# A change to a kernel

A Trainium2 kernel in raw Bass. Each change is traced through the code before it is run; then its result is given, and at the end why.

## The inputs

From the reference program:

~~~python
kernel_name = 'mk_conv_preact_d4_conv_nchw64_8cda5f'
~~~

The reference program's inputs, by name, type and shape:

~~~text
x: float32 [16, 64, 32, 32]
L0_conv_weight: float32 [64, 32, 32, 64, 3, 3]
L0_conv_bias: float32 [64, 32, 32]
L0_conv_gamma: float32 [64]
L0_conv_beta: float32 [64]
L1_conv_offset_w: float32 [18, 64, 3, 3]
L1_conv_offset_b: float32 [18]
L1_conv_mod_w: float32 [9, 64, 3, 3]
L1_conv_mod_b: float32 [9]
L1_conv_reg_w: float32 [64, 64, 3, 3]
L2_conv_w1: float32 [1, 2, 7, 7]
L2_conv_wg: float32 [1, 1, 7, 7]
L2_conv_bg: float32 [1]
L2_conv_wb: float32 [1, 1, 7, 7]
L2_conv_bb: float32 [1]
L3_conv_in_proj_weight: float32 [3, 64, 32, 32, 4]
L3_conv_in_proj_bias: float32 [3, 64, 32, 32, 4]
L3_conv_hid_proj_weight: float32 [4, 65536, 4]
L3_conv_hid_proj_bias: float32 [4, 65536]
L3_conv_out_proj_weight: float32 [4, 65536]
L3_conv_out_proj_bias: float32 [65536]
~~~

## The kernel

This version passes the check below. Parts that the changes do not touch are left out, as marked.

~~~python
import concourse.bass as bass
from concourse import mybir
from contextlib import ExitStack
F32 = mybir.dt.float32
I32 = mybir.dt.int32
U32 = mybir.dt.uint32
ALU = mybir.AluOpType
ACT = mybir.ActivationFunctionType
AX = mybir.AxisListType
B, C, H, W = 16, 64, 32, 32
P = 128
HALF = H * W // 2
RH = H // 2
WP = W + 2
TAPS = 9
GN_EPS = 1e-5
class Chain:
    def __init__(self, eng, sem, base=0):
        self.eng, self.sem, self.n = eng, sem, base
    def __call__(self, ins):
        self.n = self.n + 1
        ins.then_inc(self.sem, 1)
        self.eng.wait_ge(self.sem, self.n)
def group_norm_vector(nc, dve, link, x, t, s, row_stats=None, turn=1):
    if row_stats is None:
# ... lines 26 to 30 left out
        last = nc.vector.bn_aggr(t["mv"][:, b, :], row_stats[:, b, :])
# ... lines 32 to 45 left out
def join_groups_tensor(nc, pe, matrix, mean, n, t, s, turn=1):
    pe.wait_ge(s["row_stats"], turn)
    nc.tensor.matmul(t["ps"][:, 0:n], matrix, mean, start=True, stop=True).then_inc(s["joined_mean"], 1)
    pe.wait_ge(s["spread"], turn)
    nc.tensor.matmul(t["ps"][:, B:B + n], matrix, t["dev"][:, 0:n], start=True, stop=True).then_inc(s["joined_var"], 1)
def join_groups_scalar(nc, act, n, t, s, turn=1):
    act.wait_ge(s["var_eps"], turn)
    nc.scalar.activation(t["sd"][:, 0:n], t["var"][:, 0:n], ACT.Sqrt).then_inc(s["deviation"], 1)
STAT_SEMS = ["row_stats", "joined_mean", "spread", "joined_var", "var_eps", "deviation"]
def stat_buffers(nc, ctx, tag, ps=None):
    def sb(name, cols):
        return ctx.enter_context(nc.sbuf_tensor(f"{tag}_{name}", cols, F32))
    t = {"st": sb("st", [P, B, 6]), "mv": sb("mv", [P, B, 2])}
    for name in ("mean", "dev", "var", "sd", "scale", "shift"):
        t[name] = sb(name, [P, B])
    t["ps"] = ctx.enter_context(nc.psum_tensor(f"{tag}_ps", [P, 2 * B], F32)) if ps is None else ps
    return t
def layer0(nc, xt, d, row_stats, tables, gs):
    NQ, PX = 4, 8
    RING = 4
    G, QUAD = 4, 32
    PAIR = 2
    PARTS = 4
    CELLS = WP * WP
    grid = [t[0:TAPS * CELLS].rearrange("(k y x) c -> k y x c", y=WP, x=WP) for t in tables]
    with ExitStack() as ctx:
        def sb(name, shape):
            return ctx.enter_context(nc.sbuf_tensor(name, shape, F32))
        def sem(name):
            return ctx.enter_context(nc.semaphore(name))
        gn = stat_buffers(nc, ctx, "gn0")
        zero = sb("zero0", [WP, 2 * C])
        xh = sb("xh", [P, RH + 2, WP, B])
        win_a = sb("win_a", [P, 2, 2, 3, WP, B])
        win_b = sb("win_b", [P, 2, 2, W, B])
        ring = sb("ring", [P, RING, G, TAPS, PAIR * C])
        bias = sb("bias0", [P, HALF])
        gnmat = sb("gnmat0", [P, P])
        sums = sb("sums0", [P, 2, W // G, P])
        acc = [ctx.enter_context(nc.psum_tensor(f"acc0_{i}", [P, 2, NQ, PAIR * C], F32)) for i in range(2)]
        turn = ctx.enter_context(nc.psum_tensor("turn0", [P, W, QUAD], F32))
# ... lines 87 to 97 left out
        part = lambda i: slice(i * B // PARTS, (i + 1) * B // PARTS)
        @block.sync
        def _(sp):
            for i in range(PARTS):
                sp.dma_start(xt[:, part(i)], d["x"][:, part(i)]).then_inc(x_in[i], 16)
            for name, tile in (("gnmat", gnmat), ("bias0", bias), ("ident", ident)):
                sp.dma_start(tile[:], d[name][:]).then_inc(consts_in, 16)
            for q in range(NQ):
                sp.dma_start(ring[:, q], d["w0"][0, q]).then_inc(w_in[q], 16)
            with sp.Fori(1, RH) as r:
                for q in range(NQ):
                    sp.wait_ge(w_used, r * NQ + (q - NQ + 1))
                    sp.dma_start(ring[:, q], d["w0"][r, q]).then_inc(w_in[q], 16)
        @block.gpsimd
        def _(pool):
            nc.gpsimd.memset(xh[:], 0.0).then_inc(border_done, 1)
            nc.gpsimd.memset(zero[:], 0.0).then_inc(zero_ready, 1)
            pool.wait_ge(zero_ready, 1)
            blank = zero[:].rearrange("e (o c) -> e o c", o=1).to_broadcast([WP, TAPS, 2 * C])
            for u in range(2):
                for e in (0, H, H + 1):
                    pool.dma_start(grid[u][:, e].rearrange("k x c -> x k c"), blank).then_inc(border_out, 16)
                pool.dma_start(tables[u][TAPS * CELLS:TAPS * CELLS + 1], zero[0:1]).then_inc(border_out, 16)
            pool.wait_ge(border_out, 128)
            for u in range(2):
                for e in (0, WP - 1):
                    pool.dma_start(grid[u][:, :, e].rearrange("k y c -> y k c"), blank).then_inc(border_out, 16)
            pool.wait_ge(border_out, 192)
        @block.scalar
        def _(act):
            join_groups_scalar(nc, act, B, gn, gs)
            act.wait_ge(norm_done, 1)
            act.wait_ge(border_done, 1)
            xv = xh[:].rearrange("p r w b -> p b r w")
            for b in range(0, B, 2):
                last = nc.scalar.activation(xv[:, b, 1:RH + 1, 1:W + 1],
                                            xt[:, b, :].rearrange("p (r w) -> p r w", w=W), ACT.Identity,
                                            bias=gn["shift"][:, b:b + 1], scale=gn["scale"][:, b:b + 1])
            last.then_inc(xh_ready, 1)
            def windows(r, u, first):
                if first:
                    act.wait_ge(xh_ready, 4)
                else:
                    act.wait_ge(w_used, NQ * r - NQ)
                    act.sem_inc(slot_free, 1)
                for h in range(2):
                    src = xh[h * C:(h + 1) * C]
                    nc.scalar.activation(win_b[0:C, u, h], src[:, bass.ds(r, 1), 2:WP].rearrange("p r w b -> p (r w) b"),
                                         ACT.Copy).then_inc(win_b_ready, 1)
                    nc.scalar.activation(win_b[C:P, u, h], src[:, bass.ds(r + 1, 1), 2:WP].rearrange("p r w b -> p (r w) b"),
                                         ACT.Copy).then_inc(win_b_ready, 1)
            def copy(r, u, first):
                act.wait_ge(w_used, NQ * r + NQ)
                if not first:
                    act.wait_ge(turned, r - 1)
                for n in range(2):
                    nc.scalar.activation(sums[:, u, :, n * C:(n + 1) * C], acc[u][:, n].rearrange("p s (k o) -> p (s k) o", k=PAIR), ACT.Copy).then_inc(copied, 1)
            windows(0, 0, True)
            windows(1, 1, True)
            copy(0, 0, True)
            windows(2, 0, False)
            copy(1, 1, True)
            windows(3, 1, False)
            with act.Fori(1, RH // 2 - 1) as rr:
                copy(rr * 2, 0, False)
                windows(rr * 2 + 2, 0, False)
                copy(rr * 2 + 1, 1, False)
                windows(rr * 2 + 3, 1, False)
            copy(RH - 2, 0, False)
            copy(RH - 1, 1, False)
        @block.vector
        def _(dve):
# ... lines 170 to 185 left out
            dve.wait_ge(xh_ready, 2)
            nc.vector.tensor_copy(xh[0:C, RH + 1], xh[C:P, 1]).then_inc(xh_ready, 1)
            nc.vector.tensor_copy(xh[C:P, 0], xh[0:C, RH]).then_inc(xh_ready, 1)
            dve.wait_ge(xh_ready, 4)
            def windows(r, u, first):
                if not first:
                    dve.wait_ge(w_used, NQ * r - NQ)
                for h in range(2):
                    src = xh[h * C:(h + 1) * C]
                    nc.vector.tensor_copy(win_a[0:C, u, h], src[:, bass.ds(r, 3)]).then_inc(win_a_ready, 1)
                    nc.vector.tensor_copy(win_a[C:P, u, h, :, 0:WP - 1], src[:, bass.ds(r, 3), 1:WP]).then_inc(win_a_ready, 1)
            def store(r, u):
                dve.wait_ge(turned, r + 1)
# ... lines 199 to 217 left out
        def _(pe):
            pe.wait_ge(consts_in, 48)
            join_groups_tensor(nc, pe, gnmat[:], gn["mv"][:, :, 0], B, gn, gs)
            def turn_row(r, u, first):
                pe.wait_ge(copied, 2 * r + 2)
                if not first:
                    pe.wait_ge(row_stored, r)
                for n in range(W // G):
                    last = nc.tensor.transpose(turn[:, n * G:(n + 1) * G].rearrange("p g b -> p (g b)"), sums[:, u, n], ident[:])
                last.then_inc(turned, 1)
            def row(r, u, known):
                pe.wait_ge(win_b_ready, 4 * r + 4)
                if known is None or known >= 2:
                    pe.wait_ge(copied, 2 * r - 2)
                pe.wait_ge(win_a_ready, 4 * r + 4)
                for q in range(NQ):
                    pe.wait_ge(w_in[q], 16 * r + 16)
                    wt = ring[:, q]
                    for m in range(4):
                        for h in range(2):
                            for g in range(G):
                                j = q * PX + g * PAIR
                                pair = win_a[:, u, h, m, j:j + PAIR] if m < 3 else win_b[:, u, h, j:j + PAIR]
                                nc.tensor.matmul(acc[u][g * QUAD:(g + 1) * QUAD, h, q], pair.rearrange("p j b -> p (j b)"),
                                                 wt[:, g, 4 * h + m], start=(q == 0 and m == 0), stop=False)
                    for h in range(2):
                        for g in range(G):
                            j = q * PX + g * PAIR + 2 - h
                            last = nc.tensor.matmul(acc[u][g * QUAD:(g + 1) * QUAD, h, q],
                                                    win_a[h * C:(h + 1) * C, u, h, 2, j:j + PAIR].rearrange("p j b -> p (j b)"),
                                                    wt[h * C:(h + 1) * C, g, 8], start=False, stop=(q == NQ - 1))
                    last.then_inc(w_used, 1)
                    if q == 0 and known != 0:
                        turn_row(r - 1, 1 - u, known == 1)
            pe.wait_ge(acc_clear, 2)
            row(0, 0, 0)
            row(1, 1, 1)
            with pe.Fori(1, RH // 2) as rr:
                for u in range(2):
                    row(rr * 2 + u, u, None)
            turn_row(RH - 1, 1, False)
ENTRY = 4 * C
NT = H * W // P
def layer1(nc, xt, d, row_stats, tables, gs):
    SLOTS = NT
    LANE = 32
    CELLS = WP * WP
    JS, CHUNKS, ZS, COPIES = 4, 3, 4, 12
    WIDE = TAPS * 2 * C // CHUNKS
    PIECES = RH * 3
    FIRST, PARTS = 2, 4
    grid = [t[0:TAPS * CELLS].rearrange("(k y x) c -> k y x c", y=WP, x=WP) for t in tables]
    with ExitStack() as ctx:
        def sb(name, shape, dt=F32):
            return ctx.enter_context(nc.sbuf_tensor(name + "_1", shape, dt))
        def pb(name, shape):
            return ctx.enter_context(nc.psum_tensor(name + "_1", shape, F32))
        def sem(name):
            return ctx.enter_context(nc.semaphore(name + "_1"))
        p_stat = pb("p_stat", [P, HALF])
        gn = stat_buffers(nc, ctx, "gn1", p_stat[:, 0:2 * B])
# ... lines 279 to 284 left out
        pairs = [sb(f"pairs{u}", [P, RH, W]) for u in range(2)]
        zt = [sb(f"zt{u}", [P, JS, TAPS, 2, C]) for u in range(2)]
        gath = sb("gath", [P, SLOTS, TAPS, 4, C])
        yt = [sb(f"yt{u}", [P, 4, 2, C]) for u in range(2)]
        wconv = sb("wconv", [P, 2, P]); parts = sb("parts", [P, 3, NT, W]); fold = sb("fold", [P, NT, W]); obias = sb("obias", [P, 1]); wz = sb("wz", [P, TAPS * 2 * C])
# ... lines 290 to 292 left out
        low = sb("low", [P, NT, 18]); over = sb("over", [P, NT, 18])
# ... lines 294 to 296 left out
        p_conv = pb("p_conv", [P, 2, HALF])
        p_z = [pb(f"p_z{n}", [P, WIDE]) for n in range(ZS)]
# ... lines 299 to 302 left out
        added = sem("added"); own_rest = sem("own_rest"); slot_free = sem("slot_free");
        pad_clear = sem("pad_clear"); pad_ready = sem("pad_ready"); conv_done = sem("conv_done"); conv_taken = sem("conv_taken")
        folded = sem("folded"); z_done = sem("z_done"); z_taken = sem("z_taken"); table_out = [sem(f"table_out{u}") for u in range(2)]
        off_ready = sem("off_ready"); gate_ready = sem("gate_ready"); coords_ready = sem("coords_ready")
        gath_in = [sem(f"gath_in{s}") for s in range(SLOTS)]
        wts_ready = sem("wts_ready"); weighted = sem("weighted"); halved = sem("halved"); joined = sem("joined"); summed = sem("summed")
        y_done = sem("y_done"); y_added = sem("y_added")
        block = ctx.enter_context(nc.Block())
        xr = gath[:].rearrange("p s k n c -> p (s k n c)")[:, 0:B * HALF].rearrange("p (b x) -> p b x", b=B)
        cuts = [0, FIRST] + [i * B // PARTS for i in range(1, PARTS + 1)]
        def over_batches(eng, main):
            main(0, 0, True)
            with eng.Fori(1, B // 2) as rr:
                main(rr * 2 - 1, 1, True)
                main(rr * 2, 0, True)
            main(B - 1, 1, False)
        def known(b):
            return isinstance(b, int)
        @block.sync
        def _(sp):
            for name, tile in (("bnmat", bnmat), ("affine0", affine), ("gnmat", gnmat)):
                sp.dma_start(tile[:], d[name][:]).then_inc(bn_in, 16)
            for i in range(PARTS + 1):
                sp.dma_start(xr[:, cuts[i]:cuts[i + 1]], d["x"][:, cuts[i]:cuts[i + 1]]).then_inc(x_in[i], 16)
            for name, tile in (("wconv", wconv), ("wz", wz), ("ident", ident), ("base", base), ("obias", obias),
                               ("place_of", place_of)):
                sp.dma_start(tile[:], d[name][:]).then_inc(consts_in, 16)
            def prep(b, u):
                if not known(b):
                    sp.wait_ge(weighted, b * NT - NT)
                for J in range(JS):
                    sp.wait_ge(z_taken, b * (JS * CHUNKS) + CHUNKS * (J + 1))
                    for r in range(4):
                        y0 = 1 + 2 * (4 * J + r)
                        mine = zt[u][r * W:(r + 1) * W, J]
                        column = grid[u][:, :, 1:1 + W].rearrange("k y x c -> y x k c")
                        sp.dma_start(column[y0], mine.rearrange("x k q c -> x k (q c)")).then_inc(table_out[u], 16)
                        sp.dma_start(column[y0 + 1][:, :, 0:C], mine[:, :, 1]).then_inc(table_out[u], 16)
                        sp.dma_start(column[y0 - 1][:, :, C:2 * C], mine[:, :, 0]).then_inc(table_out[u], 16)
            def main(b, u, left):
                if left:
                    prep(b + 1, 1 - u)
            prep(0, 0)
            over_batches(sp, main)
            for u in range(2):
                sp.wait_ge(table_out[u], 16 * PIECES * (B // 2))
        @block.gpsimd
        def _(pool):
            for tile in (parts, *sides):
                nc.gpsimd.memset(tile[:], 0.0).then_inc(pad_clear, 1)
            def main(b, u, left):
                pool.wait_ge(coords_ready, b + 1)
                if known(b):
                    pool.wait_ge(table_out[u], 16 * PIECES * (b // 2 + 1))
                elif u == 0:
                    pool.wait_ge(table_out[u], b * (8 * PIECES) + 16 * PIECES)
                else:
                    pool.wait_ge(table_out[u], (b + 1) * (8 * PIECES))
                for t in range(NT):
                    if not (known(b) and b == 0):
                        pool.wait_ge(summed, b * NT + (t + 1 - SLOTS))
                        pool.sem_inc(slot_free, 1)
                    for k in range(TAPS):
                        nc.gpsimd.indirect_dma_start(
                            out=gath[:, t % SLOTS, k].rearrange("p n c -> p (n c)"), out_offset=None, in_=tables[u],
                            in_offset=bass.IndirectOffsetOnAxis(ap=idx[u][:, t, k:k + 1], axis=0),
                        ).then_inc(gath_in[t % SLOTS], 16)
            over_batches(pool, main)
        @block.scalar
        def _(act):
            def relu(b):
                nc.scalar.activation(xt[:, b, :], xt[:, b, :], ACT.Relu, bias=fused[:, 1:2], scale=fused[:, 0:1]).then_inc(relu_done, 1)
# ... lines 375 to 381 left out
            def pads(b, u):
                if not known(b):
                    act.wait_ge(z_done, b * (JS * CHUNKS) - JS * CHUNKS)
                for h in range(2):
                    half = slice(h * C, (h + 1) * C)
                    src = xt[half, bass.ds(b, 1), :].rearrange("p o (j q w) -> p q (o j) w", q=2, w=W)
                    affine = {"bias": gn["shift"][half, bass.ds(b, 1)], "scale": gn["scale"][half, bass.ds(b, 1)]}
                    js = slice(h * (RH // 2), (h + 1) * (RH // 2))
                    nc.scalar.activation(sides[u][0:C, :, js, 1:W], src[:, :, :, 0:W - 1], ACT.Identity, **affine).then_inc(pad_ready, 1)
                    nc.scalar.activation(sides[u][C:P, :, js, 0:W - 1], src[:, :, :, 1:W], ACT.Identity, **affine).then_inc(pad_ready, 1)
                    for q in range(2):
                        nc.scalar.activation(pairs[u][q * C:(q + 1) * C, js], src[:, q], ACT.Identity, **affine).then_inc(pad_ready, 1)
            def take_conv(b):
                act.wait_ge(conv_done, b + 1)
                if known(b) and b == 0:
                    act.wait_ge(consts_in, 96)
                else:
                    act.wait_ge(folded, b)
                for g in range(3):
                    lane = slice(g * LANE, (g + 1) * LANE)
                    for r in range(4):
                        row = r + g - 1
                        first, i = (1 if row < 0 else 0), row % 4
                        count = NT - 1 if row in (-1, 4) else NT
                        src = p_conv[lane, i % 2].rearrange("n (i e w) -> n i e w", e=2, w=W)[:, row // 4 + first:row // 4 + first + count, i // 2]
                        dst = parts[r * LANE:(r + 1) * LANE, g, first:first + count]
                        if g == 1:
                            nc.scalar.activation(dst, src, ACT.Identity, bias=obias[lane, 0:1]).then_inc(conv_taken, 1)
                        else:
                            nc.scalar.activation(dst, src, ACT.Copy).then_inc(conv_taken, 1)
            def take_z(b, u):
                if not known(b):
                    act.wait_ge(table_out[u], b * (8 * PIECES) if u == 0 else (b - 1) * (8 * PIECES))
                for i in range(JS * CHUNKS):
                    J, m = i // CHUNKS, i % CHUNKS
                    act.wait_ge(z_done, b * (JS * CHUNKS) + (i + 1))
                    nc.scalar.activation(zt[u][:, J, 3 * m:3 * m + 3].rearrange("p k q c -> p (k q c)"), p_z[i % ZS][:], ACT.Copy).then_inc(z_taken, 1)
            def open_gates(b):
                act.wait_ge(off_ready, b + 1)
                nc.scalar.activation(gate[:], off[:, :, 18:27], ACT.Sigmoid).then_inc(gate_ready, 1)
            def main(b, u, left):
                if left:
                    pads(b + 1, 1 - u)
                    take_conv(b + 1)
                    take_z(b + 1, 1 - u)
                    open_gates(b + 1)
# ... lines 428 to 437 left out
        def _(dve):
# ... lines 439 to 443 left out
            link(nc.vector.tensor_tensor(fused[:, 1:2], bn["mean"][:, 0:1], fused[:, 0:1], ALU.mult))
            nc.vector.tensor_tensor(fused[:, 1:2], affine[:, 1:2], fused[:, 1:2], ALU.subtract).then_inc(bn_ready, 1)
            def add_input(b):
                if b in cuts:
# ... lines 448 to 450 left out
            def input_stats(b):
                dve.wait_ge(added, b + 1)
                return nc.vector.bn_stats(gn["st"][:, b, :], xt[:, b, :])
# ... lines 454 to 472 left out
            PLACE, STEPS = 10, 13
            tt, ts = nc.vector.tensor_tensor, nc.vector.tensor_scalar
            def place(b, u):
# ... lines 476 to 481 left out
                dve.wait_ge(off_ready, b + 1)
                step(tt(pos[:], off[:, :, 0:18], base[:], ALU.add))
                step(ts(pos[:], pos[:], -1.0, float(H), ALU.max, ALU.min))
                step(nc.vector.tensor_copy(posi[:], pos[:]))
                step(nc.vector.tensor_copy(low[:], posi[:]))
                step(tt(over[:], low[:], pos[:], ALU.is_gt))
                step(tt(low[:], low[:], over[:], ALU.subtract))
                step(tt(frac[:], pos[:], low[:], ALU.subtract))
                step(ts(rest[:], frac[:], -1.0, 1.0, ALU.mult, ALU.add))
                step(nc.vector.scalar_tensor_tensor(out=flat[:], in0=low[:, :, 0::2], scalar=float(WP), in1=low[:, :, 1::2],
                                                    op0=ALU.mult, op1=ALU.add))
                tt(idx[u][:], flat[:], place_of[:], ALU.add).then_inc(coords_ready, 1)
            def weigh(b):
                step = Chain(dve, own_dve, b * STEPS + (start + PLACE))
                dve.wait_ge(gate_ready, b + 1)
                step(ts(gate[:], gate[:], 2.0, None, ALU.mult))
                step(tt(rowg[:, 0], rest[:, :, 0::2], gate[:], ALU.mult))
                step(tt(rowg[:, 1], frac[:, :, 0::2], gate[:], ALU.mult))
                for n in range(4):
                    last = tt(p_wts.rearrange("p t (k n) -> p t k n", n=4)[:, :, :, n], rowg[:, n % 2],
                              (frac if n // 2 else rest)[:, :, 1::2], ALU.mult)
                last.then_inc(wts_ready, 1)
                dve.wait_ge(wts_ready, b + 1)
            def close(b):
                mine = xt[:, bass.ds(b, 1), :].rearrange("p o x -> p (o x)")
                dve.wait_ge(y_done, b + 1)
                tt(mine, mine, p_y[:], ALU.add).then_inc(y_added, 1)
                dve.wait_ge(y_added, b + 1)
                nc.vector.bn_stats(row_stats[:, bass.ds(b, 1), :].rearrange("p o s -> p (o s)"), mine)
            def main(b, u, left):
                weigh(b)
                for t in range(NT):
                    if t == 3:
                        if not (known(b) and b == 0):
                            close(b - 1)
                        if left:
                            place(b + 1, 1 - u)
                    dve.wait_ge(gath_in[t % SLOTS], b * (16 * TAPS) + 16 * TAPS)
                    g = gath[:, t % SLOTS].rearrange("p k n c -> p (k n) c")
                    w = p_wts[:, t].rearrange("p (m o) -> p m o", o=1).to_broadcast([P, 4 * TAPS, C])
                    tt(g, g, w, ALU.mult).then_inc(weighted, 1)
                    dve.wait_ge(weighted, b * NT + (t + 1))
                    g = gath[:, t % SLOTS].rearrange("p k (s r) c -> p k s (r c)", s=2)
                    tt(g[:, :, 0], g[:, :, 0], g[:, :, 1], ALU.add).then_inc(halved, 1)
                    dve.wait_ge(halved, b * NT + (t + 1))
                    g = gath[:, t % SLOTS]
                    tt(g[:, :, 0], g[:, :, 0], g[:, :, 1], ALU.add).then_inc(joined, 1)
                    dve.wait_ge(joined, b * NT + (t + 1))
                    nc.vector.tensor_reduce(yt[u][:, t % 4, t // 4], g[:, :, 0].rearrange("p k c -> p c k"), AX.X, ALU.add).then_inc(summed, 1)
            place(0, 0)
# ... lines 532 to 535 left out
        def _(pe):
            pe.wait_ge(bn_in, 48)
            join_groups_tensor(nc, pe, bnmat[:], bn["mv"][:, 0, 0:1], 1, bn, gs, 2)
            join_groups_tensor(nc, pe, gnmat[:], gn["mv"][:, 0:FIRST, 0], FIRST, gn, gs, 3)
            pe.wait_ge(consts_in, 96)
            def convolve(b, u):
                pe.wait_ge(pad_ready, b * 8 + 8)
                if not (known(b) and b == 0):
                    pe.wait_ge(conv_taken, b * COPIES)
                for q in range(2):
                    nc.tensor.matmul(p_conv[:, q], wconv[:, 0], sides[u][:, q].rearrange("p j w -> p (j w)"), start=True, stop=False)
                    part = slice(q * C, (q + 1) * C)
                    last = nc.tensor.matmul(p_conv[:, q], wconv[part, 1], pairs[u][part].rearrange("p j w -> p (j w)"), start=False, stop=True)
                last.then_inc(conv_done, 1)
            def multiply(b, u, chunks):
                for i in chunks:
                    J, m = i // CHUNKS, i % CHUNKS
                    if not (known(b) and b == 0 and i < ZS):
                        pe.wait_ge(z_taken, b * (JS * CHUNKS) + (i + 1 - ZS))
                    nc.tensor.matmul(p_z[i % ZS][:], pairs[u][:, 4 * J:4 * J + 4].rearrange("p j w -> p (j w)"),
                                     wz[:, m * WIDE:(m + 1) * WIDE], start=True, stop=True).then_inc(z_done, 1)
            def turn_result(b, u):
                if not (known(b) and b == 0):
                    pe.wait_ge(y_added, b)
                pe.wait_ge(summed, b * NT + NT)
                for q in range(4):
                    last = nc.tensor.transpose(p_y[:, q * P:(q + 1) * P], yt[u][:, q].rearrange("p h c -> p (h c)"), ident[:])
                last.then_inc(y_done, 1)
            def main(b, u, left):
                if left:
                    convolve(b + 1, 1 - u)
                if not (known(b) and b == 0):
                    turn_result(b - 1, 1 - u)
                if left:
                    multiply(b + 1, 1 - u, range(JS * CHUNKS))
            convolve(0, 0)
            multiply(0, 0, range(JS * CHUNKS))
            join_groups_tensor(nc, pe, gnmat[:], gn_rest["mv"][:, :, 0], B - FIRST, gn_rest, gs, 4)
            over_batches(pe, main)
            turn_result(B - 1, 1)
MAP_K, REACH = 7, 3
THRESHOLD = 0.8
def layer2(nc, xt, d, early, row_stats, resid, saved, gs):
    N = B * H * W
    with ExitStack() as ctx:
        def sb(name, shape, dt=F32):
            return ctx.enter_context(nc.sbuf_tensor(name + "_2", shape, dt))
        def pb(name, shape):
            return ctx.enter_context(nc.psum_tensor(name + "_2", shape, F32))
        def sem(name):
            return ctx.enter_context(nc.semaphore(name + "_2"))
# ... lines 587 to 615 left out
        def _(sp):
            for name, tile in (("gnmat", gnmat), ("bnmat", bnmat), ("ident", ident), ("band", band), ("mbias", mbias)):
                sp.dma_start(tile[:], d[name][:]).then_inc(consts_in, 16)
            tiles, early_in = early
            for name, tile in tiles.items():
                sp.dma_start(tile[:], d[name][:]).then_inc(early_in, 16)
            rows = resid[:, 0:C * H * W].rearrange("b (c h x) -> b h c x", h=2, x=HALF)
            for b in range(B):
                sp.wait_ge(batch_done, b + 1)
                for h in range(2):
                    sp.dma_start(rows[b, h], xt[h * C:(h + 1) * C, b]).then_inc(saved, 16)
            sp.dma_start(resid[:, C * H * W:C * H * W + 2].rearrange("b (o l) -> o b l", o=1), xt[0:1, :, 0:2]).then_inc(saved, 16)
        @block.gpsimd
        def _(pool):
            nc.gpsimd.memset(pooled[:], 0.0).then_inc(zeroed, 1)
            nc.gpsimd.memset(attn[:], 0.0).then_inc(zeroed, 1)
            nc.gpsimd.memset(ones[:], 1.0).then_inc(zeroed, 1)
            for b in range(B):
                u = b % 2
                pool.wait_ge(affine_ready, b + 1)
                nc.gpsimd.tensor_tensor(upper[u][:], upper[u][:], maskc[:, b], ALU.mult).then_inc(own_pool, 1)
                pool.wait_ge(own_pool, b + 1)
                nc.gpsimd.tensor_tensor(upper[u][:], upper[u][:], lower[u][:], ALU.add).then_inc(joined, 1)
        @block.scalar
        def _(act):
            join_groups_scalar(nc, act, B, gn, gs, 5)
            act.wait_ge(norm_done, 1)
            for b in range(B):
                nc.scalar.activation(xn[:, b, :], xt[:, b, :], ACT.Identity, bias=gn["shift"][:, b:b + 1],
                                     scale=gn["scale"][:, b:b + 1]).then_inc(xn_ready, 1)
            act.wait_ge(map_conv, 1)
            nc.scalar.activation(attn[:, 1:NT + 1].rearrange("p t b -> p (t b)"), p_m[:, 0], ACT.Sigmoid).then_inc(attn_ready, 1)
            act.wait_ge(xn_ready, B)
            for b in range(B):
                if b:
                    act.wait_ge(plain_sums, 2 * b)
                nc.scalar.activation(spare[:, 0], xn[:, b], ACT.Copy, accum_out=sums[:, 2, b:b + 1]).then_inc(plain_sums, 1)
                nc.scalar.activation(spare[:, 1], xn[:, b], ACT.Square, accum_out=sums[:, 3, b:b + 1]).then_inc(plain_sums, 1)
                act.wait_ge(mask_spread, b + 1)
                nc.scalar.activation(maskc[:, b], p_g[b % 2][:], ACT.Copy).then_inc(maskc_ready, 1)
            act.wait_ge(amp2_ready, 1)
            nc.scalar.activation(amp[:], amp2[:], ACT.Sqrt).then_inc(amp_ready, 1)
            act.wait_ge(coef_ready, 1)
            for b in range(B):
                u = b % 2
                if b >= 2:
                    act.wait_ge(batch_done, b - 1)
                nc.scalar.activation(upper[u][:], xn[:, b], ACT.Identity, bias=dcst[:], scale=damp[:])
                nc.scalar.activation(lower[u][:], xn[:, b], ACT.Identity, bias=ncst[:], scale=amp[:, 1:2]).then_inc(affine_ready, 1)
        @block.vector
        def _(dve):
# ... lines 667 to 679 left out
            dve.wait_ge(attn_ready, 1)
            ts(mask[:], attn[:, 1:NT + 1], THRESHOLD, None, ALU.is_ge).then_inc(mask_ready, 1)
            dve.wait_ge(mods_conv, 1)
            dve.wait_ge(counted, 1)
# ... lines 684 to 728 left out
        def _(pe):
            pe.wait_ge(consts_in, 80)
            join_groups_tensor(nc, pe, gnmat[:], gn["mv"][:, :, 0], B, gn, gs, 5)
            for b in range(B):
                pe.wait_ge(xn_ready, b + 1)
                if b >= 2:
                    pe.wait_ge(reduced, b - 1)
                for q in range(4):
                    last = nc.tensor.transpose(p_t[b % 2][:, q].rearrange("p h c -> p (h c)"), xn[:, b, q * P:(q + 1) * P], ident[:])
                last.then_inc(turned, 1)
            def conv(out, src, m0, first, stop):
                for dt in range(3):
                    last = nc.tensor.matmul(out, band[:, m0 + dt], src[:, dt:dt + NT].rearrange("p t b -> p (t b)"),
                                            start=(first and dt == 0), stop=(stop and dt == 2))
                return last
            pe.wait_ge(zeroed, 3)
            pe.wait_ge(pooled_ready, 1)
            conv(p_m[:, 0], pooled[:, 0], 0, True, False)
            conv(p_m[:, 0], pooled[:, 1], 3, False, True).then_inc(map_conv, 1)
            pe.wait_ge(attn_ready, 1)
            conv(p_m[:, 1], attn, 6, True, True)
            conv(p_m[:, 2], attn, 9, True, True).then_inc(mods_conv, 1)
            pe.wait_ge(mask_ready, 1)
            nc.tensor.matmul(p_m[:, 3], ones[:], mask[:].rearrange("p t b -> p (t b)"), start=True, stop=True).then_inc(counted, 1)
            def spread(out, src, b):
                for q in range(4):
                    for h in range(2):
                        last = nc.tensor.matmul(out[h * C:(h + 1) * C, q * P:(q + 1) * P],
                                                src[:, h * 4 + q, b:b + 1].to_broadcast([P, C]), ident[:], start=True, stop=True)
                return last
            for b in range(B):
                if b >= 2:
                    pe.wait_ge(maskc_ready, b - 1)
                spread(p_g[b % 2], mask, b).then_inc(mask_spread, 1)
            pe.wait_ge(totals, 1)
            nc.tensor.matmul(gn["ps"][:, 0:4], bnmat[:], tot[:], start=True, stop=True).then_inc(paired, 1)
            pe.wait_ge(mod_ready, 1)
            pe.wait_ge(maskc_ready, B)
            for b in range(B):
                if b >= 2:
                    pe.wait_ge(batch_done, b - 1)
                spread(p_g[b % 2], mod[:, 0], b)
                spread(p_b[b % 2], mod[:, 1], b).then_inc(mod_spread, 1)
ATT = 4
EARLY = {"inw": [P, 3 * ATT, HALF], "inb": [P, 3 * ATT, HALF]}
def early_tiles(nc, ctx):
    tiles = {name: ctx.enter_context(nc.sbuf_tensor(name + "_early", shape, F32)) for name, shape in EARLY.items()}
    return tiles, ctx.enter_context(nc.semaphore("early_in"))
def layer3(nc, xt, d, out, early, row_stats, resid, saved, gs):
    A = ATT
    TERMS = A + 1
    LOCAL = TERMS + A
    LANE = 32
    tiles, early_in = early
    inw, inb = (tiles[name] for name in EARLY)
    with ExitStack() as ctx:
        def sb(name, shape, dt=F32):
            return ctx.enter_context(nc.sbuf_tensor(name + "_3", shape, dt))
        def pb(name, shape):
            return ctx.enter_context(nc.psum_tensor(name + "_3", shape, F32))
        def sem(name):
            return ctx.enter_context(nc.semaphore(name + "_3"))
# ... lines 791 to 828 left out
        def known(b):
            return isinstance(b, int)
        def over_batches(eng, main):
            main(0, 0, 2)
            with eng.Fori(0, B // 2 - 2) as rr:
                main(rr * 2 + 1, 1, 2)
                main(rr * 2 + 2, 0, 2)
            main(B - 3, 1, 2)
            main(B - 2, 0, 1)
            main(B - 1, 1, 0)
        @block.sync
        def _(sp):
            sp.dma_start(gnmat[:], d["gnmat"][:]).then_inc(gnmat_in, 16)
            for name, tile in (("ident", ident), ("tri", tri), ("pick", pick), ("give", give), ("edge", edge),
                               ("hidb", hidb), ("outw", outw), ("outb", outb)):
                sp.dma_start(tile[:], d[name][:]).then_inc(consts_in, 16)
            sp.wait_ge(saved, 16 * (2 * B + 1))
            def load(b):
                for h in range(2):
                    sp.dma_start(xh[h * C:(h + 1) * C], rows[bass.ds(b, 1), h].rearrange("o c x -> (o c) x")).then_inc(x_in, 16)
            def hidden_weights(a):
                sp.dma_start(hidw[a % 2][:], d["hidw"][:, a]).then_inc(hidw_in[a % 2], 16)
            sp.wait_ge(x_turned, 1)
            load(1)
            hidden_weights(0)
            hidden_weights(1)
            def main(b, u, left):
                if left == 2:
                    sp.wait_ge(x_turned, b + 2)
                    load(b + 2)
                if not (known(b) and b == 0):
                    sp.wait_ge(out_summed, b)
                sp.dma_start(xlate[:].rearrange("m (k p) -> m k p", k=4),
                             late[bass.ds(b, 1)].rearrange("o m k p -> (o m) k p")).then_inc(late_in, 16)
                if not (known(b) and b == 0):
                    sp.wait_ge(o_ready, b)
                    sp.dma_start(slots[bass.ds(b - 1, 1)].rearrange("o m k p -> (o m) k p"),
                                 o[:].rearrange("m (k p) -> m k p", k=4)).then_inc(out_done, 16)
                for a in range(A if left else A - 2):
                    sp.wait_ge(hid_scaled, b * A + (a + 1))
                    hidden_weights((a + 2) % A)
            over_batches(sp, main)
            sp.wait_ge(o_ready, B)
            sp.dma_start(slots[B - 1], o[:].rearrange("m (k p) -> m k p", k=4)).then_inc(out_done, 16)
            sp.wait_ge(out_done, 16 * B + 16)
        @block.gpsimd
        def _(pool):
            tt = nc.gpsimd.tensor_tensor
            nc.gpsimd.memset(carry[:, 0:1], 0.0).then_inc(edge_zero, 1)
            pool.sem_inc(out_done, 16)
            pool.wait_ge(early_in, 16 * len(EARLY))
            pool.wait_ge(consts_in, 128)
            def add_bias(part, n, scaled, b, done):
                pool.wait_ge(scaled, b + 1)
                tt(part[:], part[:], inb[:, n * A:(n + 1) * A], ALU.add).then_inc(done, 1)
            def take_lost(part, b, g):
                pool.wait_ge(rectified, b * 2 + (g + 1))
                pool.wait_ge(lost_ready, b * 2 + (g + 1))
                tt(part[:], part[:], expo[:], ALU.subtract).then_inc(eased, 1)
            def inputs(b, u):
                add_bias(key, 1, k_scaled, b, biased)
                add_bias(value, 2, v_scaled, b, v_ready)
                add_bias(query[u], 0, q_scaled, b, biased)
                take_lost(key, b, 0)
                take_lost(query[u], b, 1)
            def main(b, u, left):
                if left:
                    inputs(b + 1, 1 - u)
                for a in range(A):
                    pool.wait_ge(tanh_ready, b * A + (a + 1))
                    tt(gated[:, a], gated[:, a], outw[:, a], ALU.mult).then_inc(gated_ready, 1)
            inputs(0, 0)
            over_batches(pool, main)
# ... lines 902 to 925 left out
            def logarithm(b, g):
                act.wait_ge(lost_ready, b * 2 + (g + 1))
                nc.scalar.activation(lift[:], lift[:], ACT.Ln).then_inc(logd, 1)
# ... lines 929 to 932 left out
            def main(b, u, left):
                if left:
                    exponential(key, b + 1, 0)
                    logarithm(b + 1, 0)
                    exponential(query[1 - u], b + 1, 1)
                    logarithm(b + 1, 1)
                if not (known(b) and b == 0):
                    take_out(b - 1, b + 1)
                if left == 2:
                    normalise(b + 2)
                for a in range(A):
                    act.wait_ge(hid_summed, b * A + (a + 1))
                    nc.scalar.activation(gated[:, a], p_sum[(u + TERMS + a) % 2][:], ACT.Tanh).then_inc(tanh_ready, 1)
# ... lines 946 to 964 left out
            def project(part, n, scaled):
                tt(part[:], inw[:, n * A:(n + 1) * A],
                   p_turn[:].rearrange("p (o x) -> p o x", o=1).to_broadcast([P, A, HALF]), ALU.mult).then_inc(scaled, 1)
# ... lines 968 to 1012 left out
            def main(b, u, left):
                times_query(b, u, 0)
                if left:
                    dve.wait_ge(x_turned, b + 2)
                    project(key, 1, k_scaled)
                    project(value, 2, v_scaled)
                times_query(b, u, 1)
                if left:
                    project(query[1 - u], 0, q_scaled)
                denominator(b, u)
                times_query(b, u, 2)
                divide(b, u, 0)
                if left:
                    lost_part(b + 1, 0)
                times_query(b, u, 3)
                divide(b, u, 1)
                if left:
                    add_log(key, b + 1, 0)
                    keys_x_values(b + 1, 0)
                    keys_x_values(b + 1, 1)
                times_query(b, u, 4)
                if left:
                    keys_x_values(b + 1, 2)
                    keys_x_values(b + 1, 3)
                    lost_part(b + 1, 1)
                divide(b, u, 2)
                divide(b, u, 3)
                dve.wait_ge(y_ready, b * A + A)
                nc.vector.tensor_scalar(y[P - LANE:P, :, HALF - 1], y[P - LANE:P, :, HALF - 1], edge[P - LANE:P, 0:1],
                                        edge[P - LANE:P, 1:2], ALU.mult, ALU.add).then_inc(y_whole, 1)
                if left:
                    column_carries(b + 1)
                hidden(b, u, 0)
                hidden(b, u, 1)
                if left:
                    add_log(query[1 - u], b + 1, 1)
                hidden(b, u, 2)
                hidden(b, u, 3)
# ... lines 1051 to 1063 left out
        def _(pe):
# ... lines 1065 to 1075 left out
            def term(j, i):
                return key[:, i] if j == A else kv[:, j, i]
            def totals(b, js):
                if js[0] == A:
                    pe.wait_ge(q_scaled, b + 1)
# ... lines 1081 to 1145 left out
            def main(b, u, left):
                state(b, 1)
                sum_terms(b, u, 0)
                state(b, 2)
                sum_terms(b, u, 1)
                state(b, 3)
                sum_terms(b, u, 2)
                state(b, 4)
                if not (known(b) and b == 0):
                    output(b - 1)
                sum_terms(b, u, 3)
                sum_terms(b, u, 4)
                if left:
                    totals(b + 1, (A, 0, 1, 2, 3)).then_inc(totalled, 1)
                hidden_bias(b, u, 0)
                if left:
                    state(b + 1, 0)
                hidden_sum(b, u, 0)
                hidden_bias(b, u, 1)
                hidden_sum(b, u, 1)
                hidden_bias(b, u, 2)
                if left == 2:
                    turn(b + 2)
                hidden_sum(b, u, 2)
                hidden_bias(b, u, 3)
                hidden_sum(b, u, 3)
            turn(0)
            totals(0, (A, 0, 1, 2, 3)).then_inc(totalled, 1)
            state(0, 0)
            turn(1)
            over_batches(pe, main)
            output(B - 1)
def build_program(nc, d, out):
    with nc.sbuf_tensor("xt", [P, B, HALF], F32) as xt, nc.sbuf_tensor("row_stats", [P, B, 6], F32) as row_stats, ExitStack() as whole:
        gs = {name: whole.enter_context(nc.semaphore(f"norm_{name}")) for name in STAT_SEMS}
        tables = [nc.dram_tensor(f"table{u}", (TAPS * WP * WP + 1, 2 * C), F32, kind="Internal").ap() for u in range(2)]
        layer0(nc, xt, d, row_stats, tables, gs)
        layer1(nc, xt, d, row_stats, tables, gs)
        with ExitStack() as ctx:
            early = early_tiles(nc, ctx)
            resid = nc.dram_tensor("resid", (B, C * H * W + HALF), F32, kind="Internal").ap()
            saved = ctx.enter_context(nc.semaphore("saved"))
            layer2(nc, xt, d, early, row_stats, resid, saved, gs)
            layer3(nc, xt, d, out, early, row_stats, resid, saved, gs)
def layouts(inp):
# ... lines 1191 to 1207 left out
    a["affine0"] = np.stack([np.tile(f("L0_conv_gamma"), 2), np.tile(f("L0_conv_beta"), 2)], axis=1)
# ... lines 1209 to 1221 left out
    a["wz"] = wz.reshape(P, TAPS * 2 * C)
    a["ident"] = np.eye(P, dtype=np.float32)
    bias = np.concatenate([f("L1_conv_offset_b"), f("L1_conv_mod_b"), np.zeros(5, np.float32)])
    a["obias"] = np.tile(bias, 4)[:, None]
    t, k = np.arange(NT), np.arange(TAPS)
    base = np.zeros((P, NT, TAPS, 2), np.float32)
    base[..., 0] = (4 * t[None, :] + p[:, None] // W)[:, :, None] + k // 3 - 1
    base[..., 1] = (p % W)[:, None, None] + k % 3 - 1
    a["base"] = base.reshape(P, NT, 18)
    a["place_of"] = np.tile((k * (WP * WP) + WP + 1).astype(np.float32), (P, NT, 1))
    band = np.zeros((P, 4, 3, P), np.float32)
    kern = [f("L2_conv_w1")[0, 0], f("L2_conv_w1")[0, 1], f("L2_conv_wg")[0, 0], f("L2_conv_wb")[0, 0]]
    for n, w in enumerate(kern):
        for dt in range(3):
            for r in range(4):
                for q in range(4):
                    dy = 4 * (dt - 1) + r - q + REACH
                    if 0 <= dy < MAP_K:
                        for x in range(W):
# ... lines 1241 to 1243 left out
    a["mbias"] = np.tile(np.concatenate([f("L2_conv_bg"), f("L2_conv_bb")]), (P, 1))
# ... lines 1245 to 1261 left out
    a["pick"] = np.tile(np.eye(ATT + 1, 32, dtype=np.float32), (P, 1, 1))
# ... lines 1263 to 1265 left out
def kernel(**inputs):
# ... lines 1267 to 1271 left out
    d = {n[3:]: nc.dram_tensor(n, a.shape, mybir.dt.from_np(a.dtype), kind="ExternalInput").ap() for n, a in arrays.items()}
    y = nc.dram_tensor("y", (B, C * H * W), F32, kind="ExternalOutput").ap()
    build_program(nc, d, y)
    got = run_bass_kernel_spmd(nc, [arrays], core_ids=[0]).results[0]["y"]
    return np.roll(got, 1, axis=1).reshape(B, C, H, W)
~~~

## The check

Each version is built for the chip and then run in the instruction-level simulator with its race detector on. The run must end, and the outputs must be finite and agree with the reference within bounds. A version can fail by a data race, a semaphore race, a deadlock, NaN or inf, wrong values, a read of memory that it has not written, or a refusal by the build. The simulator fills memory that was never written with NaN and refuses most reads of bytes that still belong to an earlier tile.

## Change 1, to the kernel above

~~~diff
--- before.py
+++ after.py
@@ -13,6 +13,7 @@
 RH = H // 2
 WP = W + 2
 TAPS = 9
+LINES = TAPS * (WP + 1)
 GN_EPS = 1e-5
 class Chain:
     def __init__(self, eng, sem, base=0):
@@ -66,15 +67,14 @@
     G, QUAD = 4, 32
     PAIR = 2
     PARTS = 4
-    CELLS = WP * WP
-    grid = [t[0:TAPS * CELLS].rearrange("(k y x) c -> k y x c", y=WP, x=WP) for t in tables]
+    lines = [t[0:LINES * WP].rearrange("(s x) c -> s x c", x=WP) for t in tables]
     with ExitStack() as ctx:
         def sb(name, shape):
             return ctx.enter_context(nc.sbuf_tensor(name, shape, F32))
         def sem(name):
             return ctx.enter_context(nc.semaphore(name))
         gn = stat_buffers(nc, ctx, "gn0")
-        zero = sb("zero0", [WP, 2 * C])
+        zero = sb("zero0", [WP + 1, 2 * C])
         xh = sb("xh", [P, RH + 2, WP, B])
         win_a = sb("win_a", [P, 2, 2, 3, WP, B])
         win_b = sb("win_b", [P, 2, 2, W, B])
@@ -113,15 +113,15 @@
             nc.gpsimd.memset(xh[:], 0.0).then_inc(border_done, 1)
             nc.gpsimd.memset(zero[:], 0.0).then_inc(zero_ready, 1)
             pool.wait_ge(zero_ready, 1)
-            blank = zero[:].rearrange("e (o c) -> e o c", o=1).to_broadcast([WP, TAPS, 2 * C])
+            blank = zero[:].rearrange("e (o c) -> e o c", o=1).to_broadcast([WP + 1, TAPS, 2 * C])
             for u in range(2):
                 for e in (0, H, H + 1):
-                    pool.dma_start(grid[u][:, e].rearrange("k x c -> x k c"), blank).then_inc(border_out, 16)
-                pool.dma_start(tables[u][TAPS * CELLS:TAPS * CELLS + 1], zero[0:1]).then_inc(border_out, 16)
+                    pool.dma_start(lines[u][TAPS * e:TAPS * (e + 2) - 1:2].rearrange("k x c -> x k c"), blank[0:WP]).then_inc(border_out, 16)
+                pool.dma_start(tables[u][LINES * WP:LINES * WP + 1], zero[0:1]).then_inc(border_out, 16)
             pool.wait_ge(border_out, 128)
             for u in range(2):
                 for e in (0, WP - 1):
-                    pool.dma_start(grid[u][:, :, e].rearrange("k y c -> y k c"), blank).then_inc(border_out, 16)
+                    pool.dma_start(lines[u][:, e].rearrange("(y k) c -> y k c", k=TAPS), blank).then_inc(border_out, 16)
             pool.wait_ge(border_out, 192)
         @block.scalar
         def _(act):
@@ -261,12 +261,12 @@
 def layer1(nc, xt, d, row_stats, tables, gs):
     SLOTS = NT
     LANE = 32
-    CELLS = WP * WP
     JS, CHUNKS, ZS, COPIES = 4, 3, 4, 12
     WIDE = TAPS * 2 * C // CHUNKS
-    PIECES = RH * 3
+    JOIN = 4
+    PIECES = RH * 3 // JOIN
     FIRST, PARTS = 2, 4
-    grid = [t[0:TAPS * CELLS].rearrange("(k y x) c -> k y x c", y=WP, x=WP) for t in tables]
+    lines = [t[0:LINES * WP].rearrange("(s x) c -> s x c", x=WP) for t in tables]
     with ExitStack() as ctx:
         def sb(name, shape, dt=F32):
             return ctx.enter_context(nc.sbuf_tensor(name + "_1", shape, dt))
@@ -330,15 +330,16 @@
             def prep(b, u):
                 if not known(b):
                     sp.wait_ge(weighted, b * NT - NT)
-                for J in range(JS):
-                    sp.wait_ge(z_taken, b * (JS * CHUNKS) + CHUNKS * (J + 1))
+                for J in range(0, JS, JOIN):
+                    sp.wait_ge(z_taken, b * (JS * CHUNKS) + CHUNKS * (J + JOIN))
                     for r in range(4):
-                        y0 = 1 + 2 * (4 * J + r)
-                        mine = zt[u][r * W:(r + 1) * W, J]
-                        column = grid[u][:, :, 1:1 + W].rearrange("k y x c -> y x k c")
-                        sp.dma_start(column[y0], mine.rearrange("x k q c -> x k (q c)")).then_inc(table_out[u], 16)
-                        sp.dma_start(column[y0 + 1][:, :, 0:C], mine[:, :, 1]).then_inc(table_out[u], 16)
-                        sp.dma_start(column[y0 - 1][:, :, C:2 * C], mine[:, :, 0]).then_inc(table_out[u], 16)
+                        mine = zt[u][r * W:(r + 1) * W, J:J + JOIN].rearrange("x j k q c -> x (j k) q c")
+                        def column(y):
+                            return lines[u][TAPS * y:TAPS * (y + 2 * JOIN) - 1:2, 1:1 + W].rearrange("s x c -> x s c")
+                        y0 = 1 + 2 * (4 * r + J)
+                        sp.dma_start(column(y0), mine.rearrange("x s q c -> x s (q c)")).then_inc(table_out[u], 16)
+                        sp.dma_start(column(y0 + 1)[:, :, 0:C], mine[:, :, 1]).then_inc(table_out[u], 16)
+                        sp.dma_start(column(y0 - 1)[:, :, C:2 * C], mine[:, :, 0]).then_inc(table_out[u], 16)
             def main(b, u, left):
                 if left:
                     prep(b + 1, 1 - u)
@@ -488,7 +489,7 @@
                 step(tt(low[:], low[:], over[:], ALU.subtract))
                 step(tt(frac[:], pos[:], low[:], ALU.subtract))
                 step(ts(rest[:], frac[:], -1.0, 1.0, ALU.mult, ALU.add))
-                step(nc.vector.scalar_tensor_tensor(out=flat[:], in0=low[:, :, 0::2], scalar=float(WP), in1=low[:, :, 1::2],
+                step(nc.vector.scalar_tensor_tensor(out=flat[:], in0=low[:, :, 0::2], scalar=float(TAPS * WP), in1=low[:, :, 1::2],
                                                     op0=ALU.mult, op1=ALU.add))
                 tt(idx[u][:], flat[:], place_of[:], ALU.add).then_inc(coords_ready, 1)
             def weigh(b):
@@ -552,7 +553,7 @@
                     J, m = i // CHUNKS, i % CHUNKS
                     if not (known(b) and b == 0 and i < ZS):
                         pe.wait_ge(z_taken, b * (JS * CHUNKS) + (i + 1 - ZS))
-                    nc.tensor.matmul(p_z[i % ZS][:], pairs[u][:, 4 * J:4 * J + 4].rearrange("p j w -> p (j w)"),
+                    nc.tensor.matmul(p_z[i % ZS][:], pairs[u][:].rearrange("p (r j) w -> p j r w", j=JS)[:, J],
                                      wz[:, m * WIDE:(m + 1) * WIDE], start=True, stop=True).then_inc(z_done, 1)
             def turn_result(b, u):
                 if not (known(b) and b == 0):
@@ -1178,7 +1179,7 @@
 def build_program(nc, d, out):
     with nc.sbuf_tensor("xt", [P, B, HALF], F32) as xt, nc.sbuf_tensor("row_stats", [P, B, 6], F32) as row_stats, ExitStack() as whole:
         gs = {name: whole.enter_context(nc.semaphore(f"norm_{name}")) for name in STAT_SEMS}
-        tables = [nc.dram_tensor(f"table{u}", (TAPS * WP * WP + 1, 2 * C), F32, kind="Internal").ap() for u in range(2)]
+        tables = [nc.dram_tensor(f"table{u}", (LINES * WP + 1, 2 * C), F32, kind="Internal").ap() for u in range(2)]
         layer0(nc, xt, d, row_stats, tables, gs)
         layer1(nc, xt, d, row_stats, tables, gs)
         with ExitStack() as ctx:
@@ -1228,7 +1229,7 @@
     base[..., 0] = (4 * t[None, :] + p[:, None] // W)[:, :, None] + k // 3 - 1
     base[..., 1] = (p % W)[:, None, None] + k % 3 - 1
     a["base"] = base.reshape(P, NT, 18)
-    a["place_of"] = np.tile((k * (WP * WP) + WP + 1).astype(np.float32), (P, NT, 1))
+    a["place_of"] = np.tile((k * (2 * WP) + TAPS * WP + 1).astype(np.float32), (P, NT, 1))
     band = np.zeros((P, 4, 3, P), np.float32)
     kern = [f("L2_conv_w1")[0, 0], f("L2_conv_w1")[0, 1], f("L2_conv_wg")[0, 0], f("L2_conv_wb")[0, 0]]
     for n, w in enumerate(kern):
~~~

### Trace

1. The hunks, in order.
   - Module: new constant `LINES = TAPS * (WP + 1)` = 9·35 = 315.
   - layer0: `CELLS` and `grid` go and `lines` (315 lines of 34 cells of 2C) takes their place; `zero0` grows from 34 to 35 partitions.
   - layer0 pool: `blank` becomes [35, 9, 128]; the border row and border column DMAs address `lines`, and the spare row DMA row `LINES * WP` of `tables[u]`.
   - layer1: `grid` becomes `lines`, `JOIN = 4`, and `PIECES` goes from 48 to 12.
   - layer1 sync `prep`: one trip over J, four r, three DMAs each, with a later `z_taken` wait.
   - `place`: the row factor goes from WP to TAPS·WP.
   - `multiply`: the stationary operand takes every fourth group of `pairs`.
   - `build_program`: the table has 315·34 + 1 = 10711 rows.
   - `layouts`: `place_of` becomes 2·WP·k + 9·WP + 1.

2. The new address map. A cell index is low_y·306 + low_x + 68k + 306 + 1, so with y = low_y + 1 and x = low_x + 1 it is 34·(9y + 2k) + x. Line s = 9y + 2k. Can two (y, k) pairs share a line? That needs 9(y' − y) = 2(k − k'), so k − k' must be a multiple of 9, and k lies in 0..8. Each pair is distinct. With y in 0..33 (pos is clamped to −1..32) the lines run from 0 to 297 + 16 = 313. They fit in 315.

3. Precision and range. The smallest index is −306 − 1 + 307 = 0. The largest is 313·34 + 33 = 10675. The vector engine computes in fp32, exact below 2^24 by the Trainium skill's VectorE page, so 10675 is exact.

4. What does the gather read beyond the named row? `gath[:, t, k]` takes 4·C = 256 floats, two consecutive table rows of 128. At x = 33 the second row is x = 0 of line s + 1, which may now be a line that no (y, k) owns, such as line 1 or 314. Is it written? The border columns go through `lines[u][:, e].rearrange("(y k) c -> y k c", k=TAPS)`, which covers all 315 lines for e = 0 and e = 33. So line 314, cell 0 is zero, and so are the cells beside every used line. The farthest read row is 10676, below 10711.

5. Unowned lines keep unwritten interiors, cells 1..32. An index always lands on an owned line s = 9y + 2k, and the spill over the end reaches only cell 0. No NaN is gathered from them.

6. Border rows. `lines[u][TAPS * e:TAPS * (e + 2) - 1:2]`: e = 0 gives 0:17:2, nine lines 0..16; e = 32 gives 288:305:2; e = 33 gives 297:314:2, lines 297..313. Rearranged, each is [34, 9, 128], and `blank[0:WP]` is [34, 9, 128]. Do e = 32 and e = 33 collide while both are in flight? Their spans interleave, but one is on even lines and the other on odd. They share no byte.

7. Border columns are [35, 9, 128] on both sides. They do overlap cells of the border rows, and `pool.wait_ge(border_out, 128)` stands between: eight DMAs of 16 make 128, and four more make 192. Both waits still equal the counts. The two columns e = 0 and e = 33 are different cells. The memset of all 35 partitions of `zero` precedes through `zero_ready`.

8. `multiply`. Old stationary: pairs 4J..4J+3. New: `"p (r j) w -> p j r w"` with j = 4 and index J, so partition r·32 + w of `p_z` carries pair 4r + J. The operand is [128, 4, 32] with steps of 128 and 32 elements: 128 stationary columns, output [128, 384] fp32 = 1536 bytes, in one bank. Is such a stationary legal? The Trainium skill's SBUF page says an operand's partitions come from dim 0 and every later dim is an element step along the partition, with room for a 4-D pattern; all steps here stay within the row. The contraction partitions still match `wz`.

9. Does the table writer agree with that order? `mine = zt[u][r*W:(r+1)*W, 0:4]` becomes [32, 36, 2, 64], with s = 9j + k. zt's j step is 9·128 and its k step 128, so the merge is legal. `y0 = 1 + 2·4r`. `column(y)` is lines 9y : 9y + 71 : 2, which is 36 lines 9y + 2(9j + k) = 9(y + 2j) + 2k. So slot j goes to row y0 + 2j = 1 + 2(4r + j), exactly the first row of pair 4r + j. For r = 3 and j = 3: row 31.

10. Bounds of the three DMAs. r = 0: `column(0)` is 0:71:2. r = 3: y0 = 25, `column(26)` is 234:305:2, inside 315. Shapes are [32, 36, 128] for the first, and [32, 36, 64] against [32, 36, 64] for the halves. With 32 as the slowest dim the skill's DMA page gives k = 16 engines, 2·36 = 72 runs each, far from 65,535.

11. Do concurrent DMAs of one `prep` overlap? For r = 0 full cells go to odd rows 1, 3, 5, 7; the 0:C halves to rows 2, 4, 6, 8; the C:2C halves to rows 0, 2, 4, 6. For r = 1: 9..15, 10..16, and C:2C of 8..14. Row 8 takes its lower half from r = 0 and its upper half from r = 1. Nothing is written twice. Row 32 gets only 0:C, and its upper half stays the zero of the border. Cells 0 and 33 are untouched by `1:1 + W`.

12. The waits on `z_taken`. The only trip is J = 0 and waits for 12b + 12, all twelve scalar copies of batch b. For b = 0 that is 12, for b = 7 it is 96, for b = 15 it is 192. Can the later wait close a cycle? `take_z(b)` needs `table_out[u]` of batch b − 2 and `z_done`; `multiply` needs only `z_taken` and its earlier sync. Neither needs this batch's DMAs, so all twelve copies arrive first.

13. Counts with PIECES = 12. One `prep` issues 4·3 = 12 DMAs, 192 increments. Pool waits: b = 0 → 192; in the loop b = 2, u = 0 → 2·96 + 192 = 384, two batches; b = 1, u = 1 → 192; b = 15 known → 192·8 = 1536. `take_z`: b = 2 → 192, b = 3 → 2·96 = 192. The final sync wait is 1536. Every wait is for the complete set issued so far.

14. Could the next batch's writes meet the previous gather? `prep` keeps `sp.wait_ge(weighted, b * NT - NT)`, where weighted follows the gathers of b − 2 through `gath_in`. And zt[u] is rewritten only after the `table_out` wait of `take_z`. Could a later DMA fill an earlier wait? The next batch's issues on that semaphore need `z_taken` of that batch, behind the `table_out` wait in `take_z`, and `weighted`, behind the pool's wait.

15. Old names: no printed line of either layer still uses `grid` or `CELLS`. Parts of layer1, `place` and `layouts` are left out and no claim rests on them.

16. Weighing. No fault was met. The riskiest access is the spill of a gather at x = 33 into a neighbouring, possibly unowned line; it closes on the column blanking over all 315 lines. The strided stationary is second, closed by the pair order of steps 8 and 9. The forecast is a pass.

Verdict before the run: it passes the check (chance of passing: 88 in 100).

### Result

The version was refused by the build.

~~~text
AssertionError: matmul: the stationary operand (lhsT) lowers to [[512, 128], [128, 4], [1, 32]], which must be a [K, M] pattern with exactly one free dimension (got 3 dims including the partition dim); slice or rearrange lhsT so its free dims merge (the compiler back end: "RHS AP can only have one free dimension")
  line 1184, in build_program: layer1(nc, xt, d, row_stats, tables, gs)
  line 536, in layer1: @block.tensor
  line 573, in _: multiply(0, 0, range(JS * CHUNKS))
  line 556, in multiply: nc.tensor.matmul(p_z[i % ZS][:], pairs[u][:].rearrange("p (r j) w -> p j r w", j=JS)[:, J],
~~~

## Trying a fix

The message refuses the `lhsT` of `multiply`: partition entry `[512, 128]`, then two free dimensions, `[128, 4]` and `[1, 32]`, where one is allowed. Each row of `pairs` has 32 elements, and `"p (r j) w -> p j r w"` followed by `[:, J]` steps 4·32 = 128, so the dimensions cannot merge. That changed line is the fault. `convolve` reads `pairs` in natural order, so `pairs` should keep it, with stationary rows 4J..4J+3 restored. Partition group r, slot J then holds pair 4J + r, which belongs in table row 1 + 2r + 8J. To keep the joined DMAs, 8 rows must span nine tap steps: line 9y + 8k gives 9(y + 8J) + 8k = 9y + 8(9J + k). Every use of the old tap step 2 must follow.

~~~diff
--- before.py
+++ after.py
@@ -14,5 +14,6 @@
 WP = W + 2
 TAPS = 9
-LINES = TAPS * (WP + 1)
+SKIP = 8
+LINES = TAPS * (WP + SKIP - 1)
 GN_EPS = 1e-5
 class Chain:
@@ -75,5 +76,5 @@
             return ctx.enter_context(nc.semaphore(name))
         gn = stat_buffers(nc, ctx, "gn0")
-        zero = sb("zero0", [WP + 1, 2 * C])
+        zero = sb("zero0", [LINES // TAPS, 2 * C])
         xh = sb("xh", [P, RH + 2, WP, B])
         win_a = sb("win_a", [P, 2, 2, 3, WP, B])
@@ -114,8 +115,8 @@
             nc.gpsimd.memset(zero[:], 0.0).then_inc(zero_ready, 1)
             pool.wait_ge(zero_ready, 1)
-            blank = zero[:].rearrange("e (o c) -> e o c", o=1).to_broadcast([WP + 1, TAPS, 2 * C])
+            blank = zero[:].rearrange("e (o c) -> e o c", o=1).to_broadcast([LINES // TAPS, TAPS, 2 * C])
             for u in range(2):
                 for e in (0, H, H + 1):
-                    pool.dma_start(lines[u][TAPS * e:TAPS * (e + 2) - 1:2].rearrange("k x c -> x k c"), blank[0:WP]).then_inc(border_out, 16)
+                    pool.dma_start(lines[u][TAPS * e:TAPS * e + SKIP * (TAPS - 1) + 1:SKIP].rearrange("k x c -> x k c"), blank[0:WP]).then_inc(border_out, 16)
                 pool.dma_start(tables[u][LINES * WP:LINES * WP + 1], zero[0:1]).then_inc(border_out, 16)
             pool.wait_ge(border_out, 128)
@@ -336,6 +337,6 @@
                         mine = zt[u][r * W:(r + 1) * W, J:J + JOIN].rearrange("x j k q c -> x (j k) q c")
                         def column(y):
-                            return lines[u][TAPS * y:TAPS * (y + 2 * JOIN) - 1:2, 1:1 + W].rearrange("s x c -> x s c")
-                        y0 = 1 + 2 * (4 * r + J)
+                            return lines[u][TAPS * y:TAPS * y + SKIP * (TAPS * JOIN - 1) + 1:SKIP, 1:1 + W].rearrange("s x c -> x s c")
+                        y0 = 1 + 2 * (4 * J + r)
                         sp.dma_start(column(y0), mine.rearrange("x s q c -> x s (q c)")).then_inc(table_out[u], 16)
                         sp.dma_start(column(y0 + 1)[:, :, 0:C], mine[:, :, 1]).then_inc(table_out[u], 16)
@@ -554,5 +555,5 @@
                     if not (known(b) and b == 0 and i < ZS):
                         pe.wait_ge(z_taken, b * (JS * CHUNKS) + (i + 1 - ZS))
-                    nc.tensor.matmul(p_z[i % ZS][:], pairs[u][:].rearrange("p (r j) w -> p j r w", j=JS)[:, J],
+                    nc.tensor.matmul(p_z[i % ZS][:], pairs[u][:, 4 * J:4 * J + 4].rearrange("p j w -> p (j w)"),
                                      wz[:, m * WIDE:(m + 1) * WIDE], start=True, stop=True).then_inc(z_done, 1)
             def turn_result(b, u):
@@ -1230,5 +1231,5 @@
     base[..., 1] = (p % W)[:, None, None] + k % 3 - 1
     a["base"] = base.reshape(P, NT, 18)
-    a["place_of"] = np.tile((k * (2 * WP) + TAPS * WP + 1).astype(np.float32), (P, NT, 1))
+    a["place_of"] = np.tile((k * (SKIP * WP) + TAPS * WP + 1).astype(np.float32), (P, NT, 1))
     band = np.zeros((P, 4, 3, P), np.float32)
     kern = [f("L2_conv_w1")[0, 0], f("L2_conv_w1")[0, 1], f("L2_conv_wg")[0, 0], f("L2_conv_wb")[0, 0]]
~~~

The stationary is again 128 contiguous elements. Lines 9y + 8k stay distinct for k in 0..8 and end at 361, inside `LINES` = 369; the last spill reads row 12308 of 12547. Column blanking covers 41·9 lines. The joined DMAs still number 12 per batch, reach line 352 at most, and meet no common half cell. The main risk is a left-out line that relies on the old tap step, or a second refusal later in the build; a pass is expected. Chance of passing: 88 in 100.

The patched version passed the check.

The run confirms that the patched version builds and passes the check; it was not run on a chip. The patch cures the fault: the stationary slice merges again, and the joined DMAs stay. It gives up `multiply`'s new pair order and a smaller table, with 369 lines against 315. Permuting the slots that `pads` writes, with `convolve` reading them back in pair order, is another possible place to mend.

## Why change 1 failed

The deciding rule is the builder's, stated in the message: a matmul's `lhsT` takes a single free dimension, and the message attributes that limit to the compiler back end. Before the change, `pairs[u][:, 4 * J:4 * J + 4]` took four neighbouring 32-element rows, and `rearrange("p j w -> p (j w)")` flattened them. Adjacency of the four pairs protected the line; choosing every fourth pair removed it.

On a chip. The build refuses this version, so no program exists and nothing reaches a chip.

The trace in hindsight. Step 8 visited the failing line and asked "Is such a stationary legal?". It answered with the SBUF page's 4-D operand layout and concluded from "all steps here stay within the row". As the Trainium skill's SBUF page presents it, that rule concerns which partitions an operand reaches; it was taken as permission for any free pattern on a stationary operand. Step 8 also gave "steps of 128 and 32 elements"; the steps are 128 and 1, with counts 4 and 32.

The printed code gave the warning. The old line flattened its slice, and the new one dropped that merge. Other printed stationaries, such as `pair.rearrange("p j b -> p (j b)")`, also reduce to one free dim.

Step 9's pair order was consistent with step 8's operand, and the DMAs of change 1 were written for it, but joining DMAs did not require that order. The patched version keeps the pairs 4J to 4J + 3 together and changes the table's line spacing instead. Step 16 ranked the strided stationary second and closed it on value order alone, not on operand form.

To carry over. When a change reorders a matmul's stationary operand by a strided view, write out its [step, count] list and check that the free dims merge into one. A general operand encoding does not settle what the builder allows for lhsT.
